# A change to a kernel

A Trainium2 kernel in raw Bass. Each change is traced through the code before it is run; then its result is given, and at the end why.

## The inputs

From the reference program:

~~~python
kernel_name = 'mk_macaron_d1_jaxref_r8_7745a9'
~~~

The reference program's inputs, by name, type and shape:

~~~text
L0_attn_x: float32 [8, 1024, 128]
L0_attn_Wq: float32 [128, 128]
L0_attn_bq: float32 [128]
L0_attn_Wk: float32 [128, 128]
L0_attn_bk: float32 [128]
L0_attn_Wv: float32 [128, 128]
L0_attn_bv: float32 [128]
L0_attn_Wo: float32 [128, 128]
L0_attn_bo: float32 [128]
L0_ffn_wqkv: float32 [2, 128, 1536]
L0_ffn_q_scale: float32 [2, 64]
L0_ffn_k_scale: float32 [2, 64]
L0_ffn_wo: float32 [2, 512, 128]
L0_ffn_ln_g: float32 [2, 128]
L0_ffn_ln_b: float32 [2, 128]
L0_ffn_w1: float32 [2, 128, 682]
L0_ffn_b1: float32 [2, 682]
L0_ffn_w2: float32 [2, 341, 128]
L0_ffn_b2: float32 [2, 128]
~~~

## The kernel

This version passes the check below. Parts that the changes do not touch are left out, as marked.

~~~python
from contextlib import ExitStack
import numpy as np
import concourse.bass as bass
from concourse import mybir
F32 = mybir.dt.float32
BF16 = mybir.dt.bfloat16
ACT = mybir.ActivationFunctionType
ALU = mybir.AluOpType
AX_X = mybir.AxisListType.X
P = 128
HEADS, DH, WIN = 8, 64, 64
INNER = HEADS * DH
HALF = P // 2
DEPTH = 2
LAYERS = 2 * DEPTH
HID = int(P * 4 * 2 / 3)
HID_CHUNKS = [(c, min(P, HID - c)) for c in range(0, HID, P)]
GROUP = 4
GCOLS = GROUP * P
QK_SCALE = 8.0
MASKED = -1e30
# ... lines 22 to 27 stand in the diff
def rotary_tables(n):
    half = np.arange(0, DH, 2, dtype=np.float32)
    inv_freq = (1.0 / (10000.0 ** (half / DH).astype(np.float64))).astype(np.float32)
    t = np.arange(n, dtype=np.float32)
    freqs = (t[:, None] * inv_freq[None, :]).astype(np.float64)
    base = ((half + 0.4 * DH) / (1.4 * DH)).astype(np.float32)
    power = (t - n // 2) / float(WIN // 2)
    scale = base[None, :].astype(np.float64) ** power[:, None].astype(np.float64)
    cos, sin = np.cos(freqs), np.sin(freqs)
    q, k = QK_SCALE * scale, 1.0 / scale
    pair = lambda a, b: np.concatenate([a, b], axis=-1)
    out = np.stack([pair(cos * q, cos * q), pair(cos * k, cos * k),
                    pair(-sin * q, sin * q), pair(-sin * k, sin * k)])
    return out.astype(np.float32)
def window_masks():
    i = np.arange(P)[:, None] % WIN
# ... lines 44 to 50 stand in the diff
class Group:
    def __init__(self, L, row, n, pairs, i):
        self.L, self.row, self.n, self.pairs, self.i = L, row, n, pairs, i
# ... lines 54 to 56 left out
def wait(engine, semaphore, value):
    if value > 0:
        engine.wait_ge(semaphore, value)
def before(t, k, times=1):
    return times * (t.n + 1 - k)
# ... lines 62 to 65 left out
def macaron(nc, x_in, wq_in, bq_in, wk_in, bk_in, wv_att_in, bv_in, wo_att_in, bo_in,
            wqkv_in, qs_in, ks_in, wout_in, lng_in, lnb_in, w1_in, b1_in, w2_in, b2_in,
            rot_in, masks_in, id_in, out):
    B, N, D = x_in.shape
    MT = N // P
    NT = B * MT
    NG = NT // GROUP
    NP = NG // 2
    NC = len(HID_CHUNKS)
# ... lines 75 to 79 left out
    with ExitStack() as ctx:
        sb = lambda n, s, dt=F32: ctx.enter_context(nc.sbuf_tensor(n, s, dt))
        sem = lambda n: ctx.enter_context(nc.semaphore(n))
        X = sb("X", [P, NT, D])
        Y = sb("Y", [P, NT, D])
# ... lines 85 to 87 left out
        psum = ctx.enter_context(nc.psum_tensor("psum", [P, 8 * BANK], F32))
        def bank(i, lo=0, hi=BANK, rows=slice(0, P)):
            return psum[rows, i * BANK + lo:i * BANK + hi]
# ... lines 91 to 98 left out
        lnb = sb("lnb", [P, 1])
        qks = sb("qks", [P, 2, DH])
# ... lines 101 to 107 stand in the diff
        sq = sb("sq", [P, 2 * INNER])
        ssq = sb("ssq", [P, 16])
        ssq_floor = sb("ssq_floor", [P, 16])
        rnorm = sb("rnorm", [P, 16])
        qk_cos = sb("qk_cos", [P, 2, 2 * INNER])
        qk_sin = sb("qk_sin", [P, 2, 2 * INNER])
# ... lines 114 to 121 stand in the diff
        half_even, half_diff, half_diff_sq, spread, spread_eps = (
            sb(n, [P, MT]) for n in ("half_even", "half_diff", "half_diff_sq", "spread", "spread_eps"))
# ... lines 124 to 128 left out
        shared = sb("shared", [P, 10 * N])
        h = shared[:, 0:3 * N].rearrange("p (i m d) -> p i m d", i=3, m=MT)
        z = shared[:, 3 * N:4 * N].rearrange("p (i k d) -> p i k d", i=2, k=GROUP)
        zT = shared[:, 4 * N:4 * N + GCOLS]
        gate2 = shared[:, 4 * N + GCOLS:5 * N]
        o = shared[:, 5 * N:5 * N + INNER]
        oT = shared[:, 5 * N + INNER:6 * N]
# ... lines 136 to 142 stand in the diff
        th_half, th_full, theta, g_probs, g_probsT = (two(2 * i) for i in range(5))
        xT = qk_cos[:]
        g_qT = qk_sin[:]
        vo = kT[:].rearrange("p a b c -> p (a b c)")[:, 0:2 * MT * (P + 1)].rearrange(
# ... lines 147 to 153 stand in the diff
        bo = early[0:1, 9 * P:10 * P]
        bias = early[:, 10 * P:10 * P + 3]
# ... lines 156 to 162 left out
        g_rsum = sb("g_rsum", [P, 2])
        (ident_in, first_rows, first_rot, other_rot, mask_in, consts_done, wqk_in, wv_in, wo_in, w1_in_sem, w2_in_sem, scales_in, b1_psum, tables_ready,
# ... lines 165 to 178 stand in the diff
         vo_ready, shift_ready, ones_done, g_scores, th_half_ready, th_full_ready, mix_ready, theta_ready,
         top_ready, bias_ready, g_probs_ready, pT_psum, pT_ready, out_psum, g_rsum_ready, g_o, x_ready) = map(
            sem, """w_in wt_psum wt_ready fold_psum fold_ready xT_psum xT_ready proj_psum proj_ready vo_psum
# ... lines 182 to 188 stand in the diff
        blocks_in = [sem(f"blocks_in{i}") for i in range(4)]
        heads = lambda t: t.rearrange("p (h d) -> p h d", d=DH)
        def tile_at(L, row):
            return Tile(L, row, L * NT + row, row % MT) if 0 <= row < NT else None
        def group_at(L, row):
            return Group(L, row, L * NG + row, L * NP + row // 2, row % 2) if 0 <= row < NG else None
# ... lines 195 to 234 left out
        def v_bank(t):
            return 0 if t.L not in (0, DEPTH) and t.row < 3 else 1 if t.row == NT - 1 else 5
# ... lines 237 to 241 left out
        def norm_units(L, s):
            lo = 2 * (s + 4) + 6
# ... lines 244 to 250 left out
        def _(sp):
            def load_rows(b):
                sp.dma_start(X[:, b * MT:(b + 1) * MT, :], x_rows[b]).then_inc(loaded[b], 16)
            def load_rotary(lo, hi, done):
                for t in range(4):
                    sp.dma_start(rot[:, t, lo:hi, :], rot_rows[:, t, lo:hi, :]).then_inc(done, 16)
# ... lines 257 to 261 left out
            def load_projections(L):
# ... lines 263 to 266 left out
                wait(sp, attn_ready, NT * L)
# ... lines 268 to 286 left out
            def load_output(L):
                i = L % DEPTH
                wait(sp, mlp_ready, NG * L)
                for c, (lo, size) in enumerate(HID_CHUNKS):
                    sp.dma_start(w2[0:size, c, :], w2_in[i, lo:lo + size, :]).then_inc(w2_in_sem, 16)
                sp.dma_start(w2[size:size + 1, c, :], b2_in[i:i + 1, :]).then_inc(w2_in_sem, 16)
            def load_tokens(L, p):
# ... lines 294 to 297 left out
                wait(sp, x1_ready, L * NT + MT * (p + 1))
                dst, src = h[:, pairs % 3], Y[:, p * MT:(p + 1) * MT, :]
                done = h_in[pairs % 3]
                sp.dma_start(dst[:, :, 0:HALF], src[:, :, 0:HALF]).then_inc(done, 16)
                sp.dma_start(dst[1:113, :, HALF:P], src[0:112, :, HALF:P]).then_inc(done, 16)
                sp.dma_start(dst[113:P, :, HALF:P], src[112:P - 1, :, HALF:P]).then_inc(done, 16)
                sp.dma_start(dst[0:1, 1:MT, HALF:P], src[P - 1:P, 0:MT - 1, HALF:P]).then_inc(done, 16)
            def load_global():
                sp.wait_ge(pv_ready, NT * DEPTH)
# ... lines 307 to 316 left out
            def load_blocks(t):
# ... lines 318 to 321 left out
                for j in range(P // SQUARE):
                    lo = t.m * P + (1 if j * SQUARE >= HALF else 0)
                    sp.dma_start(hT[j * SQUARE:(j + 1) * SQUARE, lo:lo + P].rearrange("i (b c) -> i b c", c=SQUARE),
# ... lines 325 to 328 left out
            def local_slot(L, s):
                if t := late_tile(L, s + 6):
# ... lines 331 to 341 stand in the diff
                    load_tokens(L, (s - NT + 16) // 4)
            def mlp_slot(L, g):
# ... lines 344 to 366 left out
            sp.dma_start(mask32, masks_in.rearrange("t p c -> p t c")).then_inc(mask_in, 16)
# ... lines 368 to 377 left out
        def _(pool):
# ... lines 379 to 428 left out
            def global_slot(k):
                if k <= 0:
                    halves(DEPTH - 1, NG - 1 + k)
                if NT - 4 <= k < NT - 1:
                    lo = 2 * (k - NT + 4)
# ... lines 434 to 441 left out
        def _(act):
            def exponents(t, i):
# ... lines 444 to 447 left out
                for c in range(4 * i, 4 * i + 4):
                    last = nc.scalar.activation(probs[:, c * P:(c + 1) * P], bank(3 + i, (c % 4) * P, (c % 4 + 1) * P),
                                                ACT.Exp, bias=neg_max[:, c:c + 1])
                last.then_inc(probs_ready, 1)
# ... lines 452 to 455 left out
            def tokens(t):
# ... lines 457 to 459 left out
                nc.scalar.copy(hT[0:HALF, t.m * P:(t.m + 1) * P], bank(x, 0, P, slice(0, HALF))).then_inc(hT_ready, 1)
                nc.scalar.copy(hT[HALF:P, t.m * P + 1:(t.m + 1) * P + 1],
                               bank(x, 0, P, slice(HALF, P))).then_inc(hT_ready, 1)
            def outputs(t):
                wait(act, oT_psum, before(t, 0))
                wait(act, attn_ready, before(t, 1))
                nc.scalar.copy(oT, bank(5)).then_inc(oT_ready, 1)
# ... lines 467 to 475 stand in the diff
                wait(act, pv_ready, before(t, 1))
                nc.scalar.copy(probsT[:, cols], bank(6 + i)).then_inc(probsT_ready, 1)
            def rotated(t):
                wait(act, scores_ready, before(t, 2))
                if t.row == 0 and t.L == DEPTH:
# ... lines 481 to 488 stand in the diff
                act.wait_ge(zT_psum, t.n + 1)
                wait(act, ag_psum, 3 * t.n)
                nc.scalar.copy(zT, bank(7 if t.row else 0)).then_inc(zT_ready, 1)
            def gated(t, c):
                size = HID_CHUNKS[c][1]
                act.wait_ge(ag_psum, 3 * t.n + c + 1)
                wait(act, hid_ready, 3 * t.n + c - 2)
                if c == 0:
                    act.wait_ge(b1_ready, 2 * t.L + 2)
                nc.scalar.activation(gate[c][0:size, :], bank(pair(t.L, t.row, c)[0][1], rows=slice(0, size)),
                                     ACT.Gelu, bias=b1g[0:size, 1, c:c + 1]).then_inc(gate_ready, 1)
            def local_slot(L, s):
                if s <= 0 and (t := tile_at(L, s + 4)):
                    tokens(t)
                tail = s >= NT - 4
                if s == NT:
                    gated(group_at(L, 0), 0)
                if not tail and (t := tile_at(L, s - 2)):
# ... lines 507 to 553 left out
            def prepare(n, kind, i):
                par = n % 2
                if kind == "x":
# ... lines 557 to 559 left out
                    nc.scalar.copy(xT[:, par, i * BANK:(i + 1) * BANK], bank(piece_bank(n))).then_inc(xT_ready, 1)
# ... lines 561 to 604 left out
        def _(dve):
            def tables(L, first=0, end=MT):
# ... lines 607 to 611 left out
                for e in range(2):
                    for t in range(2):
                        lo, other = e * (DH // 2), (1 - e) * (DH // 2)
# ... lines 615 to 623 left out
            def gate_biases(L):
# ... lines 625 to 628 left out
                last = HID_CHUNKS[-1][1]
# ... lines 630 to 671 left out
            def queries(t):
# ... lines 673 to 756 left out
            def residual(t):
                dve.wait_ge(mlp_ready, t.n + 1)
                y = Y[:, t.row * GROUP:(t.row + 1) * GROUP, :].rearrange("p m d -> p (m d)")
                nc.vector.tensor_tensor(y, bank(6), y, ALU.add).then_inc(y_ready, 1)
                if t.L % DEPTH == DEPTH - 1:
                    half_done(t)
            def local_slot(L, s):
# ... lines 764 to 787 left out
                if L == 0 and s == -2:
                    dve.wait_ge(mask_in, 16)
                    nc.vector.tensor_copy(mask[:], mask32).then_inc(consts_done, 1)
                if t := tile_at(L, s + 4):
                    keys(t)
                if rows := norm_units(L, s):
                    if L == 0:
                        dve.wait_ge(loaded[rows[0] // MT], 16)
                    else:
                        dve.wait_ge(x_ready, rows[-1] + 1)
# ... lines 798 to 807 left out
                if s == NT - 2:
                    centre(group_at(L, 1))
                if s == NT - 1:
                    statistics(L, 1)
                if s == NT:
                    product(group_at(L, 0), 0)
                if s == NT + 1:
                    product(group_at(L, 0), 2)
            def mlp_slot(L, g):
                t = group_at(L, g)
# ... lines 818 to 828 stand in the diff
                product(t, 2)
                if new:
# ... lines 831 to 839 left out
            def prepare(n, kind, i):
                par = n % 2
                if kind == "w" and i == 0:
                    dve.wait_ge(w_in, 16 * 8)
                    dve.wait_ge(pv_ready, NT * DEPTH)
                    dve.wait_ge(scores_ready, NT * DEPTH)
# ... lines 846 to 862 left out
                elif kind == "p":
# ... lines 864 to 866 left out
                    nc.vector.tensor_scalar(g_qT[:, par, i * BANK:(i + 1) * BANK], bank(piece_bank(n)),
                                            qoff[:, 0:1], None, ALU.add).then_inc(proj_ready, 1)
                elif kind == "o":
# ... lines 870 to 872 left out
                    nc.vector.tensor_tensor(shift[:, par, ms.start:ms.stop, :],
                                            bank(piece_bank(n), 0, len(ms) * VU)
                                            .rearrange("p (m d) -> p m d", d=VU)[:, :, P:VU],
# ... lines 876 to 881 stand in the diff
                    wait(dve, out_psum, t.k + 1)
                    nc.vector.reciprocal(g_rsum[:, q:q + 1], acc[:, P:P + 1]).then_inc(g_rsum_ready, 1)
# ... lines 884 to 896 left out
                if t := query_at(k):
# ... lines 898 to 900 left out
                    nc.vector.scalar_tensor_tensor(out=theta[:, q, :], in0=bank(2 * q, 0, 2 * BANK),
                                                   scalar=shift[:, t.par, t.m, 2:3], in1=th_full[:, q, :],
                                                   op0=ALU.max, op1=ALU.add).then_inc(theta_ready, 1)
                    wait(dve, theta_ready, t.k + 1)
                    nc.vector.tensor_reduce(top[:, q:q + 1], theta[:, q, :], AX_X, ALU.max).then_inc(top_ready, 1)
# ... lines 906 to 913 stand in the diff
                    lo = 2 * (k - NT + 4)
                    moments(2 * NT + lo, range(lo, lo + 2))
# ... lines 916 to 919 left out
            nc.vector.memset(v[:, :, :, DH:HD1], 1.0).then_inc(consts_done, 1)
# ... lines 921 to 923 left out
            for rows in FIRST_UNITS:
                if rows[0] == 0:
                    dve.wait_ge(first_rows, 16)
                elif rows[0] == 2:
                    dve.wait_ge(loaded[0], 16)
                moments(rows[0], rows)
            dve.wait_ge(ident_in, 16)
            for w in range(2):
                nc.vector.tensor_tensor(windows16[:, w * WIN:(w + 1) * WIN], ident[:, 0:WIN], ident[:, WIN:P],
# ... lines 933 to 939 left out
        def _(pe):
            def gate_offsets(L):
# ... lines 942 to 945 left out
                for half in range(2):
                    for c, (lo, size) in enumerate(HID_CHUNKS):
                        col = half * 3 + c
                        last = nc.tensor.matmul(bank(7, col, col + 1, slice(0, size)),
                                                w1[:, half * HID + lo:half * HID + lo + size], lnb[:, 0:1],
                                                start=True, stop=True)
                last.then_inc(b1_psum, 1)
            def gates(t, c):
                banks, lag = pair(t.L, t.row, c)
                lo, size = HID_CHUNKS[c]
# ... lines 956 to 960 left out
                elif t.row == 0 and c == 1:
                    pe.wait_ge(probs_ready, 2 * NT * (t.L + 1))
                    pe.wait_ge(probsT_ready, 2 * NT * (t.L + 1) - 1)
                elif t.row == 0:
                    pe.wait_ge(hid_ready, 3 * t.n + 1)
                else:
                    pe.wait_ge(hid_ready, 3 * t.n + c + 1 - lag)
                if t.row == 1 and c == 1:
                    pe.wait_ge(x1_ready, NT * (t.L + 1))
                for half in range(2):
                    last = nc.tensor.matmul(bank(banks[half], rows=slice(0, size)),
                                            w1g[:, half * HID + lo:half * HID + lo + size], zT,
                                            start=True, stop=True)
                last.then_inc(ag_psum, 1)
            def normal_transpose(t):
                pe.wait_ge(z_ready, GROUP * (t.n + 1))
                if t.row == 0:
                    pe.wait_ge(kT_ready, 2 * NT * (t.L + 1))
                elif t.row == 1:
                    pe.wait_ge(o_ready, 2 * NT * (t.L + 1))
                else:
                    pe.wait_ge(zT_ready, t.n)
                for k in range(GROUP):
                    last = nc.tensor.transpose(bank(7 if t.row else 0, k * P, (k + 1) * P), z[:, t.i, k, :], ident[:])
                last.then_inc(zT_psum, 1)
            def combine(t):
                if t.row == 0:
                    pe.wait_ge(w2_in_sem, 16 * 4 * (t.L + 1))
                pe.wait_ge(hid_ready, 3 * t.n + 3)
                if t.row:
                    pe.wait_ge(y_ready, t.n)
                for k in range(GROUP):
                    for c, (lo, size) in enumerate(HID_CHUNKS):
                        rows = size if c < NC - 1 else size + 1
                        last = nc.tensor.matmul(bank(6, k * P, (k + 1) * P),
# ... lines 996 to 1028 stand in the diff
                else:
                    pe.wait_ge(y_ready, (t.L - 1) * NG + t.row // GROUP + 1)
                if x_bank(t) == 7 and t.row == 0:
                    pe.wait_ge(vo_ready, 3 * B)
                elif x_bank(t) != 1:
                    wait(pe, hT_ready, early_count(t, 1, 2))
                elif u := tile_at(t.L, t.row - 3):
                    wait(pe, qT_ready, before(u, 0))
                elif t.row:
                    wait(pe, rot_ready, before(t, 1, 4))
                else:
                    wait(pe, hid_ready, 3 * (t.L * NG - 4))
                nc.tensor.transpose(bank(x_bank(t), 0, P), Y[:, t.row, :], ident[:]).then_inc(staged_T, 1)
            def heads_transpose(t):
                wait(pe, o_ready, before(t, 0, 2))
                if u := tile_at(t.L, t.row + 3):
                    wait(pe, qT_ready, before(u, 0))
                if out_bank(t) == 5:
                    wait(pe, x1_ready, before(t, 1))
# ... lines 1048 to 1068 stand in the diff
                if t.row < EARLY:
                    pe.wait_ge(hT_ready, early_count(t, 0, 2))
# ... lines 1071 to 1074 left out
                elif u := tile_at(t.L, t.row - 3):
                    wait(pe, kT_ready, before(u, 0, 2))
                elif t.row == 2 and t.L not in (0, DEPTH):
                    wait(pe, v_ready, t.n - 1)
                elif t.row == 0 and t.L == DEPTH:
                    pe.wait_ge(theta_ready, NT - 1)
# ... lines 1081 to 1084 left out
            def project_v(t):
                if v_bank(t) == 1:
# ... lines 1087 to 1089 left out
                elif t.L == DEPTH and t.row == 0:
                    pe.wait_ge(pT_ready, 2 * NT)
                elif t.L == DEPTH and t.row < 3:
                    pe.wait_ge(v_ready, t.n)
                elif u := tile_at(t.L, t.row - 5):
                    wait(pe, oT_ready, before(u, 0))
                else:
                    wait(pe, v_ready, before(t, 1))
                    if u := tile_at(t.L, t.row - 2):
                        wait(pe, qT_ready, before(u, 0))
# ... lines 1100 to 1103 left out
            def project_out(t):
                wait(pe, oT_ready, before(t, 0))
                if t.row == 0:
                    pe.wait_ge(wo_in, 16 * (t.L + 1))
                if out_bank(t) == 3:
                    pe.wait_ge(probs_ready, 2 * tile_at(t.L, t.row + 2).n + 1)
                for c in range(INNER // P):
                    last = nc.tensor.matmul(bank(out_bank(t), 0, P), oT[:, c * P:(c + 1) * P], wo[:, c, :],
                                            start=(c == 0), stop=(c == INNER // P - 1))
                last.then_inc(attn_ready, 1)
            def weights_transpose(t, i):
                pe.wait_ge(probs_ready, 2 * t.n + i + 1)
                wait(pe, probsT_ready, before(t, 1, 2))
                if t.row == 0:
# ... lines 1118 to 1121 left out
                    elif i == 0:
                        pe.wait_ge(hT_ready, early_count(tile_at(t.L, 4), 0, 2))
                    else:
                        pe.wait_ge(b1_ready, 2 * t.L + 2)
                elif i == 1:
                    wait(pe, o_ready, before(t, 1, 2))
                for c in range(4 * i, 4 * i + 4):
                    last = nc.tensor.transpose(bank(6 + i, (c % 4) * P, (c % 4 + 1) * P),
                                               probs[:, c * P:(c + 1) * P], ident[:])
                last.then_inc(probsT_psum, 1)
            def keys_transpose(t):
# ... lines 1133 to 1135 left out
                else:
                    wait(pe, kT_ready, before(t, 1, 2))
                if t.row < 2 and t.L not in (0, DEPTH):
                    pe.wait_ge(v_ready, t.n + 2)
                for c in range(4):
                    last = nc.tensor.transpose(bank(0, c * P, (c + 1) * P),
                                               qkr[:, INNER + c * P:INNER + (c + 1) * P], ident[:])
                last.then_inc(qkT_psum, 1)
            def queries_transpose(t):
                if t.row < 2 and t.L == DEPTH:
                    pe.wait_ge(theta_ready, NT)
                    wait(pe, qT_ready, before(t, 1))
                elif t.row < 2 and t.L:
                    pe.wait_ge(rot_ready, 4 * (t.n + 3))
                elif t.row < NT - 2:
                    wait(pe, v_ready, before(t, -1))
                else:
                    wait(pe, x1_ready, before(t, 4))
                for c in range(4):
                    last = nc.tensor.transpose(bank(qT_bank(t), c * P, (c + 1) * P),
                                               qkr[:, c * P:(c + 1) * P], ident[:])
                last.then_inc(qkT_psum, 1)
            def local_slot(L, s):
                tile = lambda d: tile_at(L, s + d)
# ... lines 1160 to 1169 left out
                elif s == 0:
                    tokens_transpose(tile(4))
                    if L % DEPTH:
                        combine(group_at(L - 1, NG - 1))
# ... lines 1174 to 1180 stand in the diff
                    weights_transpose(tile(0), 0)
                    weights_transpose(tile(0), 1)
# ... lines 1183 to 1190 stand in the diff
                    weights_transpose(tile(0), 0)
                    project_out(tile(-2))
# ... lines 1193 to 1196 left out
                    if s == NT - 2:
                        normal_transpose(group_at(L, 0))
# ... lines 1199 to 1206 stand in the diff
                        project_qk(t, 0)
                    if t := tile(3):
# ... lines 1209 to 1214 left out
                    weights_transpose(tile(0), 1)
                    if t := tile(2):
# ... lines 1217 to 1223 stand in the diff
                else:
                    heads_transpose(tile(-2))
                    normal_transpose(group_at(L, 1))
                    gates(group_at(L, 0), 2)
                    project_out(tile(-2))
            def mlp_slot(L, g):
                t = group_at(L, g)
                new = tile_at(L + 1, g - NG + 4) if fills(L, g) else None
# ... lines 1232 to 1242 left out
                    project_qk(new, 1)
                if u := group_at(L, g + 1):
# ... lines 1245 to 1253 stand in the diff
            def prepare(n, kind, i):
                par, b = n % 2, piece_bank(n)
                if kind == "w" and i == 0:
                    pe.wait_ge(w_in, 16 * 8)
                    pe.wait_ge(hid_ready, 3 * (NG * (DEPTH - 1) + two_pairs_from(DEPTH - 1)))
                    for j in range(3):
                        last = nc.tensor.transpose(bank(0, j * P, (j + 1) * P), w_att[:, j, :], ident[:])
                    last.then_inc(wt_psum, 1)
                elif kind == "w":
# ... lines 1263 to 1270 left out
                elif kind == "x":
# ... lines 1272 to 1278 left out
                    for m in range(4 * i, 4 * i + 4):
                        last = nc.tensor.transpose(bank(b, (m % 4) * P, (m % 4 + 1) * P), Y[:, MT * n + m, :], ident[:])
                    last.then_inc(xT_psum, 1)
# ... lines 1282 to 1289 left out
                else:
# ... lines 1291 to 1294 left out
                    for j, m in enumerate(VALUES[i]):
                        last = nc.tensor.matmul(bank(b, j * VU, (j + 1) * VU),
                                                xT[:, par, m * P:(m + 1) * P], wvou, start=True, stop=True)
                    last.then_inc(vo_psum, 1)
            def global_slot(k):
                if t := query_at(k + 1):
# ... lines 1301 to 1304 left out
                    if t.k == 1:
                        pe.wait_ge(hid_ready, 3 * NG * DEPTH)
                    wait(pe, theta_ready, t.k - 1)
                    wait(pe, th_full_ready, t.k - 1)
                    for half in range(2):
                        last = nc.tensor.matmul(bank(2 * (t.m % 2) + half), g_qT[:, t.par, t.m * P:(t.m + 1) * P],
                                                xT[:, t.par, half * BANK:(half + 1) * BANK], start=True, stop=True)
                    last.then_inc(g_scores, 1)
                if k == -1:
                    combine(group_at(DEPTH - 1, NG - 1))
                if t := query_at(k - 1):
                    wait(pe, g_probs_ready, t.k + 1)
                    for i in range(2):
                        wait(pe, pT_ready, 2 * t.k)
                        for c in range(4 * i, 4 * i + 4):
                            last = nc.tensor.transpose(bank(4 + i, (c % 4) * P, (c % 4 + 1) * P),
                                                       g_probs[:, t.m % 2, c * P:(c + 1) * P], ident[:])
                        last.then_inc(pT_psum, 1)
                for n, kind, i in next_pieces(k):
                    prepare(n, kind, i)
                if t := query_at(k - 2):
# ... lines 1326 to 1332 left out
                    for c in range(MT):
                        last = nc.tensor.matmul(bank(6, 0, P + 1), g_probsT[:, t.m % 2, c * P:(c + 1) * P],
# ... lines 1335 to 1365 left out
~~~

## The check

Each version is built for the chip and then run in the instruction-level simulator with its race detector on. The run must end, and the outputs must be finite and agree with the reference within bounds. A version can fail by a data race, a semaphore race, a deadlock, NaN or inf, wrong values, a read of memory that it has not written, or a refusal by the build. The simulator fills memory that was never written with NaN and refuses most reads of bytes that still belong to an earlier tile.

## Change 1, to the kernel above

~~~diff
--- before.py
+++ after.py
@@ -22,6 +22,7 @@
 HD1 = DH + 1
 BANK = 512
 KT = WIN + P
+VALUES_KEPT = 5
 VU = P + 3
 SQUARE = 32
 EARLY = 5
@@ -44,7 +45,8 @@
     j = np.arange(P)[None, :]
     open_ = (j >= i) & (j <= i + WIN)
     first = open_ & (j >= WIN)
-    return np.stack([np.tile(np.where(m, 0.0, MASKED), (1, 4)) for m in (first, open_)]).astype(np.float32)
+    turned = [np.roll(m, WIN, axis=1) for m in (first, open_)]
+    return np.stack([np.tile(np.where(m, 0.0, MASKED), (1, 4)) for m in turned + [open_]]).astype(np.float32)
 class Tile:
     def __init__(self, L, row, n, m):
         self.L, self.row, self.n, self.m = L, row, n, m
@@ -101,7 +103,7 @@
         rot = sb("rot", [P, 4, MT, DH])
         cos = sb("cos", [P, MT, 2, DH])
         sin = sb("sin", [P, MT, 2, DH])
-        mask = sb("mask", [P, 2, BANK], BF16)
+        mask = sb("mask", [P, 3, BANK], BF16)
         windows16 = sb("windows16", [P, P], BF16)
         hT = sb("hT", [P, MT * P + 1])
         blocks = sb("blocks", [P, 2, P])
@@ -114,8 +116,8 @@
         qkr = sb("qkr", [P, 2 * INNER])
         qT = sb("qT", [P, 2, 4, P])
         kT = sb("kT", [P, 4, 4, KT])
-        v = sb("v", [P, 4, HEADS, HD1])
-        vprev = sb("vprev", [P, 4, HEADS, HD1])
+        v = sb("v", [P, VALUES_KEPT, HEADS, HD1])
+        early = sb("early", [P, 10 * P + 3])
         neg_max = sb("neg_max", [P, HEADS])
         rsum = sb("rsum", [P, HEADS])
         stats = sb("stats", [P, MT, 6])
@@ -136,7 +138,7 @@
         probsT = shared[:, 6 * N:7 * N]
         probs = shared[:, 7 * N:8 * N]
         hid01 = shared[:, 8 * N:10 * N].rearrange("p (i c n) -> p i c n", i=2, c=2)
-        mask32 = probs.rearrange("p (t c) -> p t c", t=2)
+        mask32 = shared[:, 7 * N:7 * N + 3 * BANK].rearrange("p (t c) -> p t c", t=3)
         gate = [probs[:, 0:GCOLS], probs[:, GCOLS:2 * GCOLS], gate2]
         hid = [hid01[:, :, 0, :], hid01[:, :, 1, :], hid2[:]]
         two = lambda lo: shared[:, lo * N:(lo + 2) * N].rearrange("p (i n) -> p i n", i=2)
@@ -147,7 +149,6 @@
             "p (i m d) -> p i m d", i=2, m=MT)
         wqk = sq[:, 0:P]
         wvou = sq[:, P:P + VU]
-        early = vprev[:].rearrange("p a b c -> p (a b c)")
         w_att = early[:, 0:4 * P].rearrange("p (i d) -> p i d", i=4)
         wt = early[:, 4 * P:7 * P].rearrange("p (i d) -> p i d", i=3)
         bqv = early[:, 7 * P:9 * P].rearrange("p (i d) -> p i d", i=2)
@@ -165,14 +166,14 @@
          w1g_ready, b1_ready, staged_T, hT_ready, qk_psum, v_psum, sq_ready, v_ready, ssq_ready, floor_ready,
          rnorm_ready, rot_ready, sum_ready, qkr_ready, qkT_psum, qT_ready, kT_ready,
          scores_ready, max_ready, probs_ready, probsT_psum, probsT_ready,
-         pv_ready, rsum_ready, o_ready, oT_psum, oT_ready, attn_ready, x1_ready,
+         pv_begun, pv_ready, rsum_ready, o_ready, oT_psum, oT_ready, attn_ready, x1_ready,
          stats_ready, var_ready, eps_ready, rstd_ready, z_ready, zT_psum, zT_ready, ag_psum,
          gate_ready, hid_ready, mlp_ready, y_ready, half_ready, zero_row,
          ln_stat, ln_var, ln_eps, ln_root, ln_ready, stored) = map(sem, """ident_in first_rows first_rot other_rot mask_in consts_done wqk_in wv_in wo_in
          w1_in_sem w2_in_sem scales_in b1_psum tables_ready w1g_ready b1_ready staged_T hT_ready qk_psum v_psum
          sq_ready v_ready ssq_ready floor_ready rnorm_ready rot_ready sum_ready qkr_ready
          qkT_psum qT_ready kT_ready scores_ready max_ready probs_ready probsT_psum probsT_ready
-         pv_ready rsum_ready o_ready oT_psum oT_ready attn_ready x1_ready stats_ready
+         pv_begun pv_ready rsum_ready o_ready oT_psum oT_ready attn_ready x1_ready stats_ready
          var_ready eps_ready rstd_ready z_ready zT_psum zT_ready ag_psum gate_ready hid_ready
          mlp_ready y_ready half_ready zero_row ln_stat ln_var ln_eps ln_root ln_ready stored""".split())
         (w_in, wt_psum, wt_ready, fold_psum, fold_ready, xT_psum, xT_ready, proj_psum, proj_ready, vo_psum,
@@ -182,7 +183,6 @@
             vo_ready shift_ready ones_done g_scores th_half_ready th_full_ready mix_ready theta_ready
             top_ready bias_ready g_probs_ready pT_psum pT_ready out_psum g_rsum_ready g_o x_ready""".split())
         loaded = [sem(f"loaded{b}") for b in range(B)]
-        vprev_ready = [sem(f"vprev_ready{i}") for i in range(4)]
         h_in = [sem(f"h_in{i}") for i in range(3)]
         blocks_ready = sem("blocks_ready")
         blocks_stored = [sem(f"blocks_stored{i}") for i in range(4)]
@@ -331,11 +331,6 @@
                     store_blocks(t)
                 if t := late_tile(L, s + 5):
                     load_blocks(t)
-                if t := tile_at(L, s + 3):
-                    wait(sp, v_ready, before(t, 0))
-                    sp.dma_start(vprev[WIN:P, t.m % 4], v[0:WIN, t.m % 4]).then_inc(vprev_ready[t.m % 4], 16)
-                    lo = v[WIN:P, (t.m - 1) % 4] if t.m else v[0:WIN, 0]
-                    sp.dma_start(vprev[0:WIN, t.m % 4], lo).then_inc(vprev_ready[t.m % 4], 16)
                 if s == 2:
                     load_output(L)
                 if s in (NT - 16, NT - 12, NT - 8):
@@ -467,9 +462,7 @@
             def values(t):
                 wait(act, v_psum, before(t, 0))
                 wait(act, pv_ready, before(t, 4))
-                if u := tile_at(t.L, t.row - 3):
-                    act.wait_ge(vprev_ready[u.m % 4], 32 * (u.n // 4 + 1))
-                nc.scalar.copy(v[:, t.m % 4, :, 0:DH], heads(bank(v_bank(t)))).then_inc(v_ready, 1)
+                nc.scalar.copy(v[:, t.n % VALUES_KEPT, :, 0:DH], heads(bank(v_bank(t)))).then_inc(v_ready, 1)
             def weights(t, i):
                 cols = slice(i * BANK, (i + 1) * BANK)
                 act.wait_ge(probsT_psum, 2 * t.n + i + 1)
@@ -481,8 +474,8 @@
                     act.wait_ge(out_psum, NT)
                 act.wait_ge(qkT_psum, 2 * t.n + 1)
                 src = bank(0).rearrange("p (c n) -> p c n", n=P)
-                nc.scalar.copy(kT[:, (t.m + 1) % 4, :, 0:WIN], src[:, :, WIN:P]).then_inc(kT_ready, 1)
-                nc.scalar.copy(kT[:, t.m % 4, :, WIN:KT], src).then_inc(kT_ready, 1)
+                nc.scalar.copy(kT[:, (t.m + 1) % 4, :, P:KT], src[:, :, WIN:P]).then_inc(kT_ready, 1)
+                nc.scalar.copy(kT[:, t.m % 4, :, 0:P], src).then_inc(kT_ready, 1)
                 act.wait_ge(qkT_psum, 2 * t.n + 2)
                 nc.scalar.copy(qT[:, t.m % 2].rearrange("p c n -> p (c n)"), bank(qT_bank(t))).then_inc(qT_ready, 1)
             def normal(t):
@@ -818,11 +811,11 @@
                 new = tile_at(L + 1, g - NG + 4) if fills(L, g) else None
                 if u := group_at(L, g + 1):
                     centre(u)
+                if u := group_at(L, g - 2):
+                    residual(u)
                 if fills(L, g) and (u := tile_at(L + 1, g - NG + 2)):
                     norms(u)
                 product(t, 0)
-                if u := group_at(L, g - 2):
-                    residual(u)
                 product(t, 1)
                 if new:
                     queries(new)
@@ -876,6 +869,8 @@
                                             uoff[:].unsqueeze(1).to_broadcast([P, len(ms), 3]),
                                             ALU.add).then_inc(shift_ready, 1)
             def global_slot(k):
+                if k <= 0:
+                    residual(group_at(DEPTH - 1, NG - 1 + k))
                 if t := query_at(k - 3):
                     q = t.m % 2
                     acc = bank(6, 0, P + 1)
@@ -906,8 +901,6 @@
                     wait(dve, top_ready, t.k + 1)
                     nc.vector.tensor_scalar(bias_top[:, q:q + 1], top[:, q:q + 1], -0.1, None,
                                             ALU.mult).then_inc(bias_ready, 1)
-                if k <= 0:
-                    residual(group_at(DEPTH - 1, NG - 1 + k))
                 for n, kind, i in next_pieces(k):
                     prepare(n, kind, i)
                 if NT - 4 <= k < NT - 1:
@@ -996,33 +989,36 @@
                                                 hid[c][0:rows, t.i, k * P:(k + 1) * P], w2[0:rows, c, :],
                                                 start=(c == 0), stop=(c == NC - 1))
                 last.then_inc(mlp_ready, 1)
-            def scores(t):
-                wait(pe, qT_ready, before(t, 0))
-                wait(pe, kT_ready, before(t, 0, 2))
-                wait(pe, x1_ready, before(t, 3))
-                wait(pe, probs_ready, before(t, 1, 2))
-                if t.row == 0 and t.L == DEPTH:
-                    pe.wait_ge(theta_ready, NT)
-                    pe.wait_ge(pT_ready, 2 * NT)
-                elif t.row == 0:
-                    wait(pe, hid_ready, 3 * NG * t.L)
-                for w in range(2):
-                    for i in range(2):
-                        rows, queries = slice(WIN * i, WIN * i + WIN), slice(WIN * w, WIN * w + WIN)
-                        nc.tensor.matmul(bank(3 + i, rows=queries), windows16[rows, queries],
-                                         mask[rows, 0 if w == 0 and t.m == 0 else 1, :],
-                                         start=True, stop=False, skip_group_check=True)
-                lo = 0 if t.m else WIN
-                for hh in range(4):
+            def scores(t, second):
+                if not second:
+                    wait(pe, qT_ready, before(t, 0))
+                    wait(pe, kT_ready, before(t, 0, 2))
+                    wait(pe, x1_ready, before(t, 3))
+                    wait(pe, probs_ready, before(t, 1, 2))
+                    if t.row == 0 and t.L == DEPTH:
+                        pe.wait_ge(theta_ready, NT)
+                        pe.wait_ge(pT_ready, 2 * NT)
+                    elif t.row == 0:
+                        wait(pe, hid_ready, 3 * NG * t.L)
+                    for w in range(2):
+                        for i in range(2):
+                            rows, queries = slice(WIN * i, WIN * i + WIN), slice(WIN * w, WIN * w + WIN)
+                            nc.tensor.matmul(bank(3 + i, rows=queries), windows16[rows, queries],
+                                             mask[rows, 2 if w else 1 if t.m else 0, :],
+                                             start=True, stop=False, skip_group_check=True)
+                blocks_of = 2 if t.m else 1
+                for hh in (2, 3) if second else (0, 1):
                     for i in range(2):
                         rows = slice(DH * i, DH * i + DH)
                         q = qT[rows, t.m % 2, hh, :]
                         k = kT[rows, t.m % 4, hh, :]
-                        nc.tensor.matmul(bank(3 + i, hh * P + lo, (hh + 1) * P, slice(0, WIN)), q[:, 0:WIN],
-                                         k[:, lo:P], start=False, stop=True, skip_group_check=True)
+                        own_then_before = k.rearrange("p (b j) -> p b j", j=WIN)[:, 0:2 * blocks_of - 1:2, :]
+                        to = bank(3 + i, hh * P, hh * P + blocks_of * WIN, slice(0, WIN)).rearrange("p (b j) -> p b j", j=WIN)
+                        nc.tensor.matmul(to, q[:, 0:WIN], own_then_before, start=False, stop=True, skip_group_check=True)
                         last = nc.tensor.matmul(bank(3 + i, hh * P, (hh + 1) * P, slice(WIN, P)), q[:, WIN:P],
-                                                k[:, WIN:KT], start=False, stop=True, skip_group_check=True)
-                last.then_inc(scores_ready, 1)
+                                                k[:, 0:P], start=False, stop=True, skip_group_check=True)
+                if second:
+                    last.then_inc(scores_ready, 1)
             def tokens_transpose(t):
                 if t.L % DEPTH == 0:
                     pe.wait_ge(ln_ready, 2 * NT * (t.L // DEPTH) + t.row + 1)
@@ -1048,21 +1044,29 @@
                 for c in range(INNER // P):
                     last = nc.tensor.transpose(bank(5, c * P, (c + 1) * P), o[:, c * P:(c + 1) * P], ident[:])
                 last.then_inc(oT_psum, 1)
-            def weigh_values(t):
-                pe.wait_ge(vprev_ready[t.m % 4], 32 * (t.n // 4 + 1))
-                wait(pe, o_ready, before(t, 1, 2))
-                pe.wait_ge(probsT_ready, 2 * t.n + 2)
-                for h in range(HEADS):
-                    at_h = (h % 2) * BANK + (h // 2) * P
-                    col = (h % 4) * HD1
-                    bk = (7, 2)[h // 4]
-                    nc.tensor.matmul(bank(bk, col, col + HD1, slice(WIN, P)),
-                                     probsT[:, at_h + WIN:at_h + P], v[:, t.m % 4, h, :],
-                                     start=True, stop=True)
-                    last = nc.tensor.matmul(bank(bk, col, col + HD1, slice(0, WIN)),
-                                            probsT[:, at_h:at_h + WIN], vprev[:, t.m % 4, h, :],
-                                            start=True, stop=True)
-                last.then_inc(pv_ready, 1)
+            def weigh_values(t, second):
+                if second:
+                    pe.wait_ge(pv_begun, t.n + 1)
+                else:
+                    wait(pe, v_ready, before(t, 0))
+                    wait(pe, o_ready, before(t, 1, 2))
+                    pe.wait_ge(probsT_ready, 2 * t.n + 2)
+                for j in range(HEADS // 2):
+                    for i in range(2):
+                        h = j + HEADS // 2 * (second ^ i)
+                        at_h = (h % 2) * BANK + (h // 2) * P
+                        col = (h % 4) * HD1
+                        rows = slice(WIN * i, WIN * i + WIN)
+                        for w in range(2):
+                            alone = w == 0 and t.m == 0
+                            if alone and i == 1:
+                                continue
+                            n = t.n - 1 if i > w else t.n
+                            last = nc.tensor.matmul(bank((7, 2)[h // 4], col, col + HD1, slice(WIN * w, WIN * w + WIN)),
+                                                    probsT[rows, at_h + WIN * w:at_h + WIN * w + WIN],
+                                                    v[rows, n % VALUES_KEPT, h, :], start=j == 0 and (alone or not second),
+                                                    stop=alone or bool(second), skip_group_check=True)
+                last.then_inc(pv_ready if second else pv_begun, 1)
             def project_qk(t, i):
                 if t.row == 0 and i == 0:
                     pe.wait_ge(wqk_in, 16 * (t.L + 1))
@@ -1174,7 +1178,8 @@
                     project_qk(tile(4), 0)
                     if L == 0:
                         pe.wait_ge(consts_done, 9)
-                    scores(tile(0))
+                    scores(tile(0), 0)
+                    scores(tile(0), 1)
                     project_v(tile(3))
                     project_qk(tile(4), 1)
                     gate_offsets(L)
@@ -1183,8 +1188,9 @@
                     keys_transpose(tile(2))
                     queries_transpose(tile(2))
                 elif NT - 4 <= s < NT:
-                    scores(tile(0))
-                    weigh_values(tile(-1))
+                    for second in range(2):
+                        scores(tile(0), second)
+                        weigh_values(tile(-1), second)
                     heads_transpose(tile(-2))
                     if t := tile(3):
                         project_v(t)
@@ -1199,8 +1205,9 @@
                     if s == NT - 1:
                         gates(group_at(L, 0), 0)
                 elif s < NT:
-                    scores(tile(0))
-                    weigh_values(tile(-1))
+                    for second in range(2):
+                        scores(tile(0), second)
+                        weigh_values(tile(-1), second)
                     if t := tile(-2):
                         heads_transpose(t)
                     if t := tile(4):
@@ -1217,7 +1224,8 @@
                         keys_transpose(t)
                         queries_transpose(t)
                 elif s == NT:
-                    weigh_values(tile(-1))
+                    weigh_values(tile(-1), 0)
+                    weigh_values(tile(-1), 1)
                     heads_transpose(tile(-2))
                     gates(group_at(L, 0), 1)
                     project_out(tile(-2))
@@ -1245,9 +1253,9 @@
                     normal_transpose(u)
                 if fills(L, g) and (u := tile_at(L + 1, g - NG + 3)):
                     project_v(u)
-                combine(group_at(L, g - 1))
                 if len(pieces) > 1:
                     prepare(0, *pieces[1])
+                combine(group_at(L, g - 1))
                 if fills(L, g) and (u := tile_at(L + 1, g - NG + 2)):
                     keys_transpose(u)
                     queries_transpose(u)
~~~

### Trace

1. Hunks in order.
- Constants: `VALUES_KEPT = 5`.
- Host masks: three planes, with planes 0 and 1 rolled by 64 columns.
- `mask` becomes [P,3,512] BF16.
- `v` gets five slots; `vprev` is gone; `early` becomes its own tensor of 1283 columns.
- `mask32` spans `shared` 7N to 7N+1536.
- The `early` alias line goes, `pv_begun` is added, `vprev_ready` is removed.
- SP: the two `vprev` DMAs and their `v_ready` wait are removed.
- ACT `values`: slot `t.n % 5`, `vprev_ready` wait removed. ACT `rotated`: own keys at 0:128, previous window at 128:192.
- DVE: `residual` moves earlier in `mlp_slot` and `global_slot`.
- PE: `scores` (banks 3, 4) and `weigh_values` (banks 7, 2) are split in halves and interleaved. `combine` moves after `prepare(0, *pieces[1])`.

2. Space per partition: `v` grows 520 floats (+2080 B), `mask` grows 512 BF16 (+1024 B), and `early` replaces 2080 floats with 1283 (−3188 B). The net is −84 B. The last `early` user is `bias = early[:, 10 * P:10 * P + 3]`, ending at exactly 1283.

3. `mask32` now reaches 512 columns into `hid01`, since 8N is `hid01`'s start (N = 1024). Does anything write there before the DVE copy at L=0, s=-2? `hid01` holds MLP products, the first at s=NT, and the bias row lives in `hid2` because the last chunk is c=2. `probs` is first written by exponents after scores, which follow `pe.wait_ge(consts_done, 9)`, and the mask copy increments `consts_done`. Start-up lines left out might touch 8N, but no printed line does. Closed on the printed lines.

4. Mask meaning. Originally j in 0..63 is the previous window and 64..127 the own window. A roll by 64 gives own first, then previous. PE uses plane `2 if w else 1 if t.m else 0`. Window 0 gets a rolled plane (the first-tile one when m=0) and window 1 the plain `open_`. Mask rows repeat with period 64, so `mask[rows]` for i=1 holds the same data as for i=0.

5. Keys. `kT` slot m%4 has blocks 0, 1 (own tile) and 2 (last 64 tokens of tile m-1). For m=3, `[:, 0:3:2]` picks blocks 0 and 2: own window 0, then previous, matching the rolled mask. For m=0 the slice is `0:1:2`, one block, and output columns 64..127 keep the mask's -1e30 from `start=True`, so exp gives 0. Window 1 uses `k[:, 0:P]`: tokens 0..63 (before), 64..127 (own), matching plane 2. Operand shapes are [64,2,64] for both moving and output, at most 128 columns inside one bank, with all partition movement in dim 0.

6. Is the `kT` overwrite ordered? `rotated(t)` writes slots m and m+1 after `scores_ready >= n-1`, so tiles through n-2 are scored. The slots belonged to n-4 and n-3. `scores_ready` now rises only in the second half, after the last read. The reader waits for `kT_ready >= 2(n+1)`. Closed.

7. Values. Tile n writes slot n%5, previously tile n-5's, which is read by tiles n-5 and n-4. `wait(act, pv_ready, before(t, 4))` requires n-3 increments, so tiles through n-4 are finished. For n=5: `pv_ready >= 2`, tiles 0 and 1 done, slot 0 free. At n=32 the same count holds because n runs on, and slot 2 was tile 27's. The ones column is memset over all slots by `v[:, :, :, DH:HD1]`. The removed `vprev_ready` wait guarded only DMA reads that are gone. `weigh_values` waits `v_ready >= n+1`, covering n and n-1.

8. Value rows. `probsT` is key-major. Window 0, i=0: own window against v rows 0..63 of n. i=1: previous window against rows 64..127 of n-1, since `i > w` only there. Window 1: both halves from n. With m=0, `alone and i == 1` is skipped, and the skipped weights are zero.

9. Row tiles on one bank. The Trainium skill (PSUM page) says two TensorE writes from different row tiles of one tiling mode into one bank and quadrant collide. First half: i=0 takes heads 0-3 (bank 7), i=1 heads 4-7 (bank 2). Second half: swapped. Between them stands `pe.wait_ge(pv_begun, t.n + 1)`, and the increment is on the last matmul of the first half, j=3, i=1, w=1, which is never skipped. The skill's TensorE page states that matmuls complete in program order, so the one increment covers both row tiles. The next tile's first half waits for `o_ready >= 2n`. In scores, i=0 goes to bank 3 and i=1 to bank 4, throughout both halves.

10. Written bits. For m>0, the first half has `start` at j=0 for each i and w. It clears the bank over two whole quadrants; j=1..3 find clear bits and overwrite. The second half has no start and adds. For m=0, w=0: bank 7 starts in the first half and is complete; bank 2 is first touched in the second half, where `alone` gives start at j=0, and j=1..3 overwrite. Could that clear window 1's partial sums in bank 2? Those are in partitions 64..127, other quadrants. Closed. Interleaved scores use banks 3 and 4, so no start there touches 7 or 2.

11. Deadlock from interleaving. `scores_ready` for tile s now lies behind `weigh_values(tile(-1), 0)`, needing o of s-2 and `probsT_ready >= 2s`. Might DVE take the maximum of s before o of s-2? In slot s-1 `weights_transpose(tile(0), 1)` waits `o_ready, before(t, 1, 2)` = 2(s-1), which is o of s-2, before PE reaches scores(s). That closes it for rows above 0; where the transposed tile is row 0, tile s-2 belongs to no slot of this layer.

12. Might ACT run exponents of s before `weights(s-1, 1)`? PE issues that transpose in slot s-1, and ACT's own wait there is `pv_ready >= s-1`, met in slot s-1, so the copy can run in that slot. ACT's slot order is left out, so this cannot be closed by a line. The old code also needed that copy before `keys_transpose(tile(2))`, so it precedes `rotated` of s+2 in any case.

13. The moved residuals. In mlp slot g, `residual(g-2)` needs `combine(g-2)`, issued in PE slot g-1. That combine needs `hid_ready` of group g-2 and `y_ready` from residual g-3, both earlier on DVE. `normal_transpose` of group g in PE slot g-1 needs `centre(g)`, DVE slot g-1, also earlier. In `global_slot`, k=-1 takes group NG-2 (combined in PE slot NG-1), and k=0 takes NG-1, combined in PE slot -1. No cycle.

14. `combine` after `prepare(0, *pieces[1])`: a cycle would need the piece to wait on this combine. The printed `w`, i=0 waits are `w_in`, and `hid_ready`, an earlier product count; the other waits are left out. DVE's preparation of earlier pieces stands behind residual g-2, whose combine is from the previous PE slot. No printed cycle.

15. Removed SP wait. The `vprev` block also held SP behind `v_ready`. `load_tokens` and `load_output` have waits on `x1_ready` and `mlp_ready`. `load_blocks` writes `hT`, and its waits are left out; no printed line shows dependence on the removed one. `early` loses its sharing with `vprev`, so fewer orders are required.

16. Weighing: layout, masks, slots, bits and row-tile ordering agree on all boundary cases. The riskiest new access is the second-half write of bank 2 from rows 0..63 after rows 64..127, closed by `pe.wait_ge(pv_begun, t.n + 1)`. The remaining risk is a hang from ACT's unseen order in step 12. The forecast is a pass.

Verdict before the run: it passes the check (chance of passing: 76 in 100).

### Result

The version passed the check. It also gave the right result on a Trainium2 chip.

## Why change 1 passed

A near version failed with a data race:

~~~text
PsumBankConflict: PSUM bank conflict (core 0): PE WRITE(psum) and the earlier PE WRITE(psum) both use PSUM bank 2, partitions 64-95, and nothing orders them: the earlier instruction is PE instruction #109 and engine PE is only synchronized with PE instructions through #69. PSUM collision: two Tensor Engine matmuls from different row tiles (stationary operands at SBUF partitions 64 and 0, tiling mode 64x64) write the same PSUM bank quadrant (partitions 64-127 and 64-127) without ordering. The PE array runs different row tiles of one tiling mode concurrently; on trn2 this is NRT error 1004 (PSUM_COLLISION) at 4 or more fp32 columns per matmul and silently wrong sums at 1-2 columns.
[cut]
~~~

From that version to this one (the hunks that bear on the fault; 6 others are left out):

~~~diff
--- before.py
+++ after.py
@@ -167,5 +167,5 @@
          rnorm_ready, rot_ready, sum_ready, qkr_ready, qkT_psum, qT_ready, kT_ready,
          scores_ready, max_ready, probs_ready, probsT_psum, probsT_ready,
-         pv_ready, rsum_ready, o_ready, oT_psum, oT_ready, attn_ready, x1_ready,
+         pv_begun, pv_ready, rsum_ready, o_ready, oT_psum, oT_ready, attn_ready, x1_ready,
          stats_ready, var_ready, eps_ready, rstd_ready, z_ready, zT_psum, zT_ready, ag_psum,
          gate_ready, hid_ready, mlp_ready, y_ready, half_ready, zero_row,
@@ -174,5 +174,5 @@
          sq_ready v_ready ssq_ready floor_ready rnorm_ready rot_ready sum_ready qkr_ready
          qkT_psum qT_ready kT_ready scores_ready max_ready probs_ready probsT_psum probsT_ready
-         pv_ready rsum_ready o_ready oT_psum oT_ready attn_ready x1_ready stats_ready
+         pv_begun pv_ready rsum_ready o_ready oT_psum oT_ready attn_ready x1_ready stats_ready
          var_ready eps_ready rstd_ready z_ready zT_psum zT_ready ag_psum gate_ready hid_ready
          mlp_ready y_ready half_ready zero_row ln_stat ln_var ln_eps ln_root ln_ready stored""".split())
@@ -1043,26 +1045,27 @@
                     last = nc.tensor.transpose(bank(5, c * P, (c + 1) * P), o[:, c * P:(c + 1) * P], ident[:])
                 last.then_inc(oT_psum, 1)
-            def weigh_values(t):
-                wait(pe, v_ready, before(t, 0))
-                wait(pe, o_ready, before(t, 1, 2))
-                pe.wait_ge(probsT_ready, 2 * t.n + 2)
-                for first in range(2):
-                    for j in range(HEADS // 2):
-                        for i in range(2):
-                            h = j + HEADS // 2 * (first ^ i)
-                            at_h = (h % 2) * BANK + (h // 2) * P
-                            col = (h % 4) * HD1
-                            bk = (7, 2)[h // 4]
-                            rows = slice(WIN * i, WIN * i + WIN)
-                            for w in range(2):
-                                alone = w == 0 and t.m == 0
-                                if alone and i == 1:
-                                    continue
-                                n = t.n - 1 if i > w else t.n
-                                last = nc.tensor.matmul(bank(bk, col, col + HD1, slice(WIN * w, WIN * w + WIN)),
-                                                        probsT[rows, at_h + WIN * w:at_h + WIN * w + WIN],
-                                                        v[rows, n % VALUES_KEPT, h, :], start=alone or first == 0,
-                                                        stop=alone or first == 1, skip_group_check=True)
-                last.then_inc(pv_ready, 1)
+            def weigh_values(t, second):
+                if second:
+                    pe.wait_ge(pv_begun, t.n + 1)
+                else:
+                    wait(pe, v_ready, before(t, 0))
+                    wait(pe, o_ready, before(t, 1, 2))
+                    pe.wait_ge(probsT_ready, 2 * t.n + 2)
+                for j in range(HEADS // 2):
+                    for i in range(2):
+                        h = j + HEADS // 2 * (second ^ i)
+                        at_h = (h % 2) * BANK + (h // 2) * P
+                        col = (h % 4) * HD1
+                        rows = slice(WIN * i, WIN * i + WIN)
+                        for w in range(2):
+                            alone = w == 0 and t.m == 0
+                            if alone and i == 1:
+                                continue
+                            n = t.n - 1 if i > w else t.n
+                            last = nc.tensor.matmul(bank((7, 2)[h // 4], col, col + HD1, slice(WIN * w, WIN * w + WIN)),
+                                                    probsT[rows, at_h + WIN * w:at_h + WIN * w + WIN],
+                                                    v[rows, n % VALUES_KEPT, h, :], start=j == 0 and (alone or not second),
+                                                    stop=alone or bool(second), skip_group_check=True)
+                last.then_inc(pv_ready if second else pv_begun, 1)
             def project_qk(t, i):
                 if t.row == 0 and i == 0:
~~~

The easiest place to break is `weigh_values`. Contraction is split over `rows = slice(WIN * i, WIN * i + WIN)`, so stationary operands start at SBUF partition 0 or 64. These are different row tiles. Each bank receives sums from both.

In the first half i=0 writes bank 7 and i=1 writes bank 2; `second ^ i` swaps them in the second. What keeps the swap safe is `pe.wait_ge(pv_begun, t.n + 1)`, met by the increment on the first half's last matmul. The rule is in the PSUM skill page and in the message: two row tiles of one tiling mode may not write one bank quadrant unordered.

The near version ran both halves in one loop with no wait between them. Its message names bank 2, operands at partitions 64 and 0, outputs at 64-127. That is likely an i=1, w=1 matmul of the first half against an i=0, w=1 matmul of the second.

The near version also had `start=alone or first == 0`, giving every head of a first half a start. By the PSUM page each would clear the earlier heads' bits in that bank, so the second half would overwrite them (not run to that point). Here `start=j == 0 and (alone or not second)` gives one start per bank and window. For m=0, window 0, bank 2 it comes in the second half and clears only the quadrants of partitions 0-63.

The trace in hindsight. The forecast was right. Steps 9 and 10 decided it: the row-tile swap closed by `pv_begun`, and the single start per bank and window. The recounted numbers hold: the net −84 B, `pv_ready >= 2` for n=5, slot 2 for n=32, and the `o_ready` count of 2(s-1). Steps 12, 14 and 15 met left-out lines: ACT's slot order, the waits of `pieces[1]`, and those of `load_blocks`. Step 3 left start-up writes unseen. The pass shows that none of these fails the check; the correct chip result is separate evidence that the kernel runs there.

To carry over. When matmuls from different SBUF row tiles of one tiling mode accumulate into one PSUM bank quadrant, check for a wait or an explicit drain at each change of row tile, and that only the first matmul of the bank and quadrant group carries the start flag.
